# Folded linear chain: codebook weights, top-2 expert low-rank terms, per-item adapters

A Trainium2 kernel in raw Bass, and a series of changes to it. Each change is traced through the code, then its result is given.

A first phase folds the early layers into `e_hi` and `e_lo`, each value being kept as a high and a low part, and each call of `product` being three matmuls. Four groups of 512 tokens follow: three in a `Fori` loop and a last one unrolled. In each group the tensor engine runs `low_rank`, `x3_main`, `x3_close` and two `y_product` calls over the eight banks of `ps`, while the scalar engine makes the high parts and stores the output. The vector engine makes the low parts and the gating, gpsimd adds identity blocks and copies adapter columns, and the sync engine loads `xraw`, `raw` and `bs_raw`. Only semaphore counts order the engines; some counts start with a credit, so that the first uses of a buffer pass their waits.

## The inputs

The reference program's inputs, by name, type and shape:

~~~text
x: float32 [8, 256, 1024]
condB_codebook: float32 [8]
itok_B_0_7: int32 [8]
itok_B_0_23: int32 [8]
itok_B_0_15: int32 [8]
L0_cond_weight: float32 [1024, 1024]
L0_cond_scale_log: float32 [1024, 8, 1]
L0_cond_lora_A: float32 [64, 1024]
L0_cond_lora_B: float32 [1024, 64]
L1_cond_W: float32 [1024, 1024]
L1_cond_Wr: float32 [8, 1024]
L1_cond_A: float32 [8, 16, 1024]
L1_cond_B: float32 [8, 1024, 16]
L2_cond_W: float32 [1024, 1024]
L2_cond_b: float32 [1024]
L2_cond_lora_As: float32 [32, 1024, 16]
L2_cond_lora_Bs: float32 [32, 16, 1024]
L3_cond_weight: float32 [16, 1024, 1024]
~~~

## The kernel

This version passes the check below. Parts that the changes do not touch are left out, as marked.

~~~python
from contextlib import ExitStack
import concourse.bass as bass
from concourse import mybir
F32 = mybir.dt.float32
F32R = mybir.dt.float32r
I32 = mybir.dt.int32
ALU = mybir.AluOpType
ACT = mybir.ActivationFunctionType
AX_X = mybir.AxisListType.X
P = 128
D = 1024
KT = D // P
NB = 8
TB = 256
TG = 512
G = NB * TB // TG
NE = 8
R1 = 16
ER = NE * R1
R0 = 64
R2 = 16
NL = 8
U0 = D
UE = U0 + NB * R2
A0 = UE + R2
UO = A0 + ER + NE
EW = UO + R2
TW = ER + NE + R2
S1W = (UE - 0) // 3
S2W = 436
assert 3 * S1W == UE and 3 * S2W >= UO and 3 * S2W <= EW and S1W + P <= 512
RAW = 4
TILES = [("lora_b", 0), ("lora_a", 0), ("bcat", 0)]
for _k in range(KT):
    TILES += [("w2", _k), ("w1", _k)]
TILES += [("as", 0), ("a", 0)]
TILES += [("w1", KT + _k) for _k in range(2 * KT)]
NO_SPLIT = 2
LEVELS = NL - 1
BEATS = KT * LEVELS
def phase1_plan():
    plan, beat = [], 0
    def beats(n):
        nonlocal beat
        out = [("beat", b) for b in range(beat, min(beat + n, BEATS + LEVELS))]
        beat += len(out)
        return out
    for n in range(NO_SPLIT, len(TILES)):
# ... lines 49 to 57 left out
def chunk(q):
    return (0, q * S1W, S1W) if q < 3 else (1, (q - 3) * S2W, S2W)
def build(nc, x, cb, lang, id2, id3, w0, scale_log, lora_a, lora_bt, w1, wrt, at, bcat,
          w2t, b, las, lbs, w3t, y):
    plan = phase1_plan()
    with ExitStack() as ctx:
        def sb(name, shape, dt):
            return ctx.enter_context(nc.sbuf_tensor(name, shape, dt))
        def sem(name):
            return ctx.enter_context(nc.semaphore(name))
        e_hi = sb("e_hi", [P, KT, EW], F32R)
        e_lo = sb("e_lo", [P, KT, EW], F32R)
        with ExitStack() as early:
            w0_n = early.enter_context(nc.sbuf_tensor("w0_n", [P, KT, D], F32))
            w0_delta = early.enter_context(nc.sbuf_tensor("w0_delta", [P, KT, D], F32))
# ... lines 73 to 75 left out
        ring_lo = sb("ring_lo", [P, 4, 512], F32R)
        raw = sb("raw", [P, RAW, D], F32)
        xraw = sb("xraw", [P, 2, D], F32)
        tmp = sb("tmp", [P, 6, 512], F32)
# ... lines 80 to 107 left out
        ps = ctx.enter_context(nc.psum_tensor("ps", [P, 8, 512], F32))
# ... lines 109 to 119 left out
        s_w0t = [sem(f"s_w0_{t}") for t in range(KT)]
        s_raw = [sem(f"s_raw{i}") for i in range(RAW)]
        diag_done = sem("diag_done")
        hi_done = sem("hi_done")
# ... lines 124 to 142 left out
        s_zero = sem("s_zero")
        s_x = [sem(f"s_x{i}") for i in range(2)]
        s_w3 = [sem(f"s_w3_{i}") for i in range(RAW)]
        s_bs = sem("s_bs")
        x_hi_done = sem("x_hi_done")
        x_lo_done = sem("x_lo_done")
        x_used = sem("x_used")
        w3_diag = sem("w3_diag")
        w3_hi = sem("w3_hi")
        w3_lo = sem("w3_lo")
        ring_free = sem("ring_free")
        now_ready = sem("now_ready")
        bs_hi1 = sem("bs_hi1")
        bs_done = sem("bs_done")
        t_done = sem("t_done")
        gate = sem("gate")
        e_exp = sem("e_exp")
        g_done = sem("g_done")
        gt_mm = sem("gt_mm")
        gt_hi_done = sem("gt_hi_done")
        gt_done = sem("gt_done")
        h2_mm = sem("h2_mm")
        h2_tok_done = sem("h2_tok_done")
        h2t_mm = sem("h2t_mm")
        h2_hi_done = sem("h2_hi_done")
        h2_done = sem("h2_done")
        x3_mm = sem("x3_mm")
        x3_hi_done = sem("x3_hi_done")
        x3_done = sem("x3_done")
        y_mm = sem("y_mm")
        y_free = sem("y_free")
        y_out = [sem(f"y_out{i}") for i in range(4)]
        block = ctx.enter_context(nc.Block())
        def raw_use(n):
            return n % RAW, 16 * (n // RAW + 1)
        as_n = TILES.index(("as", 0))
        def as_extra(n):
            return 16 * (NB - 1) if n >= as_n and n % RAW == as_n % RAW else 0
        def diag_count(n):
            return sum(TILES[i][0] in ("w1", "w2") for i in range(n + 1))
        SET_RSCL, SET_END = 1, 23
        Y_BANKS = [[3, 4, 5, 6], [0, 2, 1, 7]]
        X_CREDIT, W3_CREDIT = 2, 2 * RAW
        GATE_STEPS, GATE_DV = 21, 14
        @block.sync
        def _(sp):
            sp.dma_start(ids_sb[0:1, 0, :], id2.rearrange("(o n) -> o n", o=1)).then_inc(s_ids, 16)
            sp.dma_start(ids_sb[0:1, 1, :], id3.rearrange("(o n) -> o n", o=1)).then_inc(s_ids, 16)
            def small(dst, src):
                sp.dma_start(dst, src).then_inc(s_small, 16)
            def load_raw(n):
                kind, t = TILES[n]
                slot, _ = raw_use(n)
                if n - RAW >= NO_SPLIT:
                    sp.wait_ge(lo_done, n - RAW - NO_SPLIT + 1)
                elif n >= RAW:
                    sp.wait_ge(delta_mm, 2 * KT)
                k = t % KT
                if kind == "lora_b":
                    sp.dma_start(raw[0:R0, slot, :], lora_bt).then_inc(s_raw[slot], 16)
                elif kind == "lora_a":
                    sp.dma_start(raw[0:R0, slot, :], lora_a).then_inc(s_raw[slot], 16)
                elif kind == "as":
                    for i in range(NB):
                        a = sp.value_load(ids_sb[0:1, 0, i:i + 1], min_val=0, max_val=las.shape[0] - 1)
                        sp.dma_start(raw[:, slot, i * P:(i + 1) * P],
                                     las[bass.ds(a, 1)].rearrange("a p c -> p (a c)")).then_inc(s_raw[slot], 16)
                else:
                    src = {"bcat": bcat, "a": at}.get(kind)
                    if src is None:
                        src = (w1 if kind == "w1" else w2t)[k * P:(k + 1) * P, :]
                    sp.dma_start(raw[:, slot, :], src).then_inc(s_raw[slot], 16)
            def load_w0(t):
                sp.dma_start(w0_n[:, t, :], w0[t * P:(t + 1) * P, :]).then_inc(s_w0t[t], 16)
            load_raw(0)
            load_raw(1)
            small(scl[:, :, :], scale_log)
            small(cbt[:, 0, :], cb.rearrange("(o n) -> o n", o=1).to_broadcast([P, NL]))
            small(lang_i[:, :], lang.rearrange("(o n) -> o n", o=1).to_broadcast([P, NB]))
            small(wr_raw[:, :, :], wrt)
            small(bias_col[:, :], b)
            load_raw(2)
            load_raw(3)
            load_w0(0)
            sp.wait_ge(s_ids, 32)
            w0_at = 1
            for n in range(4, len(TILES)):
                load_raw(n)
                if TILES[n][0] == "w1" and TILES[n][1] % 2 == 0 and w0_at < KT:
                    load_w0(w0_at)
                    w0_at += 1
            def load_x(g, i):
                sp.wait_ge(x_lo_done, 4 * g + i + 1)
                sp.dma_start(xraw[:, i % 2, :], x[bass.ds(g, 1), :, i * D:(i + 1) * D]
                             .rearrange("g p c -> p (g c)")).then_inc(s_x[i % 2], 16)
            def load_w3(g, j, k):
                slot = k % RAW
                a = sp.value_load(ids_sb[0:1, 1, bass.ds(2 * g + j, 1)], min_val=0,
                                  max_val=w3t.shape[0] - 1)
                sp.wait_ge(w3_lo, 2 * (16 * g + 8 * j + k + 1))
                sp.dma_start(raw[:, slot, :], w3t[bass.ds(a, 1), k * P:(k + 1) * P, :]
                             .rearrange("a p c -> p (a c)")).then_inc(s_w3[slot], 16)
            def load_bs(g):
                for j in range(2):
                    a = sp.value_load(ids_sb[0:1, 0, bass.ds(2 * g + j, 1)], min_val=0,
                                      max_val=lbs.shape[0] - 1)
                    sp.wait_ge(bs_done, 2 * g)
                    for c in range(3):
                        sp.dma_start(bs_raw[32 * c + R2 * j:32 * c + R2 * (j + 1), :],
                                     lbs[bass.ds(a, 1)].rearrange("a r c -> (a r) c")).then_inc(s_bs, 16)
            def group(g, last):
                load_bs(g)
                for k in range(KT):
                    load_w3(g, 0, k)
                if not last:
                    for i in range(4):
                        load_x(g + 1, i)
                for k in range(KT):
                    load_w3(g, 1, k)
            for i in range(4):
                load_x(0, i)
            with sp.Fori(0, G - 1) as g:
                group(g, False)
            group(G - 1, True)
        @block.gpsimd
        def _(pool):
            pool.memset(ident[:, :], 0.0).then_inc(s_ident, 1)
            pool.iota(iota_i[:, :], pattern=[[1, NE]], base=0, channel_multiplier=0).then_inc(s_iota, 1)
            pool.wait_ge(s_ident, 1)
            pool.affine_select(out=ident[:, :], in_=ident[:, :], compare_op=ALU.not_equal, fill=1.0, base=0,
                               pattern=[[-1, P]], channel_multiplier=1).then_inc(s_ident, 1)
            pool.memset(e_hi[:, :, UE:A0].bitcast(F32), 0.0).then_inc(s_zero, 1)
            pool.memset(e_lo[:, :, UE:A0].bitcast(F32), 0.0).then_inc(s_zero, 1)
            pool.memset(e_hi[:, :, UO:EW].bitcast(F32), 0.0).then_inc(s_zero, 1)
            pool.memset(e_lo[:, :, UO:EW].bitcast(F32), 0.0).then_inc(s_zero, 1)
            pool.memset(h2_tok[:, :, :], 0.0).then_inc(s_zero, 1)
            pool.wait_ge(s_ident, 2)
            def add_identity(n):
                kind, t = TILES[n]
                slot, landed = raw_use(n)
                d = raw[:, slot, (t % KT) * P:(t % KT + 1) * P]
                pool.wait_ge(s_raw[slot], landed + as_extra(n))
                pool.tensor_tensor(d, d, ident[:, :], ALU.add).then_inc(diag_done, 1)
            def make_n(j):
                if j == 0:
                    pool.wait_ge(s_set, SET_RSCL)
                pool.wait_ge(s_w0t[j], 16)
                pool.wait_ge(delta_out, 2 * (j + 1))
                pool.tensor_tensor(w0_n[:, j, :], w0_n[:, j, :], w0_delta[:, j, :], ALU.add).then_inc(n_done, 1)
                pool.wait_ge(n_done, 2 * j + 1)
                v = w0_n[:, j, :].rearrange("p (g c) -> p g c", g=NE)
                pool.tensor_tensor(v, v, rscl[:, j, :].unsqueeze(2).to_broadcast([P, NE, P]),
                                   ALU.mult).then_inc(n_done, 1)
            def ste(j):
                for h in range(2):
                    a, nn = lvl[j % 2][:, h, :], w0_n[:, j, h * 512:(h + 1) * 512]
                    pool.wait_ge(q_add, 14 * j + 12 + h + 1)
                    pool.tensor_tensor(a, a, nn, ALU.subtract).then_inc(q_ste, 1)
                    pool.wait_ge(q_ste, 4 * j + 2 * h + 1)
                    pool.tensor_tensor(a, a, nn, ALU.add).then_inc(q_ste, 1)
            def w0_identity(j):
                h, c = j * P // 512, j * P % 512
                d = acc[j % 2][:, h, c:c + P]
                pool.wait_ge(q_scaled, 2 * (j + 1))
                pool.tensor_tensor(d, d, ident[:, :], ALU.add).then_inc(q_diag, 1)
# ... lines 308 to 319 left out
            def now(g):
                pool.wait_ge(h2_mm, g)
                for j, at_col in ((0, UE), (1, UO)):
                    cols = bass.ds(U0 + R2 * j + 2 * R2 * g, R2)
                    pool.tensor_copy(e_hi[:, :, at_col:at_col + R2], e_hi[:, :, cols]).then_inc(now_ready, 1)
                    pool.tensor_copy(e_lo[:, :, at_col:at_col + R2], e_lo[:, :, cols]).then_inc(now_ready, 1)
                    pool.tensor_copy(br_now_hi[:, j, :], br_hi[:, cols]).then_inc(now_ready, 1)
                    pool.tensor_copy(br_now_lo[:, j, :], br_lo[:, cols]).then_inc(now_ready, 1)
            def w3_identity(g, j, k):
                slot = k % RAW
                d = raw[:, slot, k * P:(k + 1) * P]
                pool.wait_ge(s_w3[slot], 16 * (4 * g + 2 * j + k // RAW + 1))
                pool.tensor_tensor(d, d, ident[:, :], ALU.add).then_inc(w3_diag, 1)
            def group(g, last):
                for j in range(2):
                    for k in range(KT):
                        w3_identity(g, j, k)
                        if j == 0 and k == 5 and not last:
                            now(g + 1)
# ... lines 339 to 344 left out
        def _(act):
# ... lines 346 to 396 left out
                    act.activation(w0_hi[:, j - 1, :].rearrange("p (h c) -> p h c", h=2),
                                   acc[(j - 1) % 2][:, :, :], ACT.Copy).then_inc(q_hi, 1)
            def evac(q):
                step, c0, w = chunk(q)
                for m in range(KT):
                    act.wait_ge(bank_done, KT * q + m + 1)
                    ins = act.activation(e_hi[:, m, c0:c0 + w], ps[:, m, 0:w], ACT.Copy)
                    if step == 0 and m < 3:
                        ins.then_inc(ev_hi, 1)
                        ins = act.activation(br_hi[:, c0 + m * P:c0 + (m + 1) * P], ps[:, m, w:w + P], ACT.Copy)
                    ins.then_inc(ev_hi, 1)
            act.wait_ge(s_set, SET_END)
            for kind, n in plan:
                if kind == "split":
                    split_hi(n)
                elif kind == "beat":
                    beat(n)
                else:
                    evac(n)
            def split_x(g, i):
                act.wait_ge(s_x[i % 2], 16 * (2 * g + i // 2 + 1))
                act.activation(x_hi[:, 2 * i:2 * i + 2, :], xraw[:, i % 2, :].rearrange("p (c t) -> p c t", c=2),
                               ACT.Copy).then_inc(x_hi_done, 1)
            def split_w3(g, j, k):
                act.wait_ge(w3_diag, 16 * g + 8 * j + k + 1)
                for h in range(2):
                    old = 2 * k + h - 4
                    done = (2 * KT - 2) * (2 * g + j)
                    if old >= 0:
                        act.wait_ge(ring_free, done + (2 * KT - 2) + old + 1)
                    elif old < -2:
                        act.wait_ge(ring_free, done + (2 * KT - 2) + old + 3)
                    else:
                        act.wait_ge(y_mm, 4 * (2 * g + j) + 2 * (old + 3))
                    act.activation(ring_hi[:, (2 * k + h) % 4, :], raw[:, k % RAW, h * 512:(h + 1) * 512],
                                   ACT.Copy).then_inc(w3_hi, 1)
            def y_evac(g, j):
                for i in range(4):
                    n = 8 * g + 4 * j + i
                    h, t = divmod(i, 2)
                    act.wait_ge(y_mm, 4 + n + 1)
                    act.wait_ge(y_out[i], 16 * (2 * g + j))
                    act.activation(tmp[:, i, :], ps[:, Y_BANKS[j][2 * t + h], :], ACT.Copy).then_inc(y_free, 1)
                    act.wait_ge(y_free, KT + n + 1)
                    act.dma_start(y[bass.ds(4 * g + 2 * j + t, 1), :, h * 512:(h + 1) * 512]
                                  .rearrange("t p c -> p (t c)"), tmp[:, i, :]).then_inc(y_out[i], 16)
            def group(g, last):
                split_w3(g, 0, 0)
                split_w3(g, 0, 1)
                act.wait_ge(gate, GATE_STEPS * g + GATE_DV)
                act.activation(gw[:, 1, :], gw[:, 0, :], ACT.Exp).then_inc(e_exp, 1)
                act.wait_ge(s_bs, 96 * (g + 1))
                act.wait_ge(x3_mm, KT * g)
                for h in range(2):
                    act.activation(bs_half[h], bs_raw[:, h * 512:(h + 1) * 512], ACT.Copy).then_inc(bs_hi1, 1)
                act.wait_ge(gt_mm, g + 1)
                act.activation(gt_hi, ps[:, 7, :], ACT.Copy).then_inc(gt_hi_done, 1)
                act.wait_ge(h2_mm, g + 1)
                for j in range(2):
                    src = ps[:, 5 + j, 0:2 * TW].rearrange("p (t c) -> p t c", t=2)
                    src = src[:, :, 0:R2] if j == 0 else src[:, :, TW - R2:TW]
                    act.activation(h2_tok[:, 2 * j:2 * j + 2, R2 * j:R2 * (j + 1)], src, ACT.Copy,
                                   scale=2.0).then_inc(h2_tok_done, 1)
                act.wait_ge(h2t_mm, g + 1)
                act.activation(h2_k[0:32, :], ps[0:32, 7, :], ACT.Copy).then_inc(h2_hi_done, 1)
                act.activation(h2_k[32:64, :], ps[0:32, 7, :], ACT.Copy).then_inc(h2_hi_done, 1)
                for m in range(KT):
                    act.wait_ge(x3_mm, KT * g + m + 1)
                    act.activation(x3_hi[:, m, :], ps[:, m % 5, :], ACT.Identity,
                                   bias=bias_col[:, m:m + 1]).then_inc(x3_hi_done, 1)
                for k in range(2, KT):
                    split_w3(g, 0, k)
                    if k >= 4 and not last:
                        if k == 4:
                            act.wait_ge(x_used, g + 1)
                        split_x(g + 1, k - 4)
                split_w3(g, 1, 0)
                split_w3(g, 1, 1)
                y_evac(g, 0)
                for k in range(2, KT):
                    split_w3(g, 1, k)
                y_evac(g, 1)
            act.sem_inc(y_free, KT)
            for i in range(4):
                split_x(0, i)
            with act.Fori(0, G - 1) as g:
                group(g, False)
            group(G - 1, True)
            for i in range(4):
                act.wait_ge(y_out[i], 16 * 2 * G)
        @block.vector
        def _(dve):
            steps = [0]
            def link(ins):
                steps[0] += 1
                ins.then_inc(s_set, 1)
                dve.wait_ge(s_set, steps[0])
            dve.wait_ge(s_exp, 1)
            link(dve.reciprocal(rscl[:, :, :], scl[:, :, :]))
            raw_cb, cbn, neg, t = cbt[:, 0, :], cbt[:, 1, :], cbt[:, 2, :], cbt[:, 3, 0:LEVELS]
            link(dve.tensor_scalar(neg, raw_cb, -1.0, None, ALU.mult))
            link(dve.tensor_tensor(neg, neg, raw_cb, ALU.max))
            link(dve.tensor_reduce(cbs[:, 0:1], neg, AX_X, ALU.max))
            link(dve.tensor_scalar(cbs[:, 1:2], cbs[:, 0:1], 1e-8, None, ALU.max))
            link(dve.reciprocal(cbs[:, 2:3], cbs[:, 1:2]))
            link(dve.tensor_scalar(cbn, raw_cb, cbs[:, 2:3], None, ALU.mult))
            link(dve.tensor_tensor(t, cbn[:, 0:LEVELS], cbn[:, 1:NL], ALU.add))
            link(dve.tensor_scalar(t, t, 0.5, None, ALU.mult))
            def s(i):
                return thr[:, i:i + 1]
            def tt(i):
                return cbt[:, 3, i:i + 1]
            link(dve.tensor_copy(s(3), tt(3)))
            link(dve.tensor_tensor(s(1), tt(1), s(3), ALU.min))
            link(dve.tensor_tensor(s(5), tt(5), s(3), ALU.max))
            link(dve.tensor_tensor(s(0), tt(0), s(1), ALU.min))
            link(dve.tensor_tensor(s(6), tt(6), s(5), ALU.max))
            link(dve.tensor_tensor(s(2), tt(2), s(3), ALU.min))
            link(dve.tensor_tensor(s(2), s(2), s(1), ALU.max))
            link(dve.tensor_tensor(s(4), tt(4), s(3), ALU.max))
            link(dve.tensor_tensor(s(4), s(4), s(5), ALU.min))
            link(dve.tensor_tensor(dif[:, 0:LEVELS], cbn[:, 1:NL], cbn[:, 0:LEVELS], ALU.subtract))
            dve.wait_ge(s_iota, 1)
            link(dve.tensor_copy(iota_f[:, :], iota_i[:, :]))
            link(dve.tensor_copy(lang_f[:, :], lang_i[:, :]))
            link(dve.tensor_tensor(lbias[:, :, :], iota_f[:, :].unsqueeze(1).to_broadcast([P, NB, NE]),
                                   lang_f[:, :].unsqueeze(2).to_broadcast([P, NB, NE]), ALU.is_equal))
            link(dve.tensor_scalar(lbias[:, :, :], lbias[:, :, :], 5.0, None, ALU.mult))
            assert steps[0] == SET_END, steps[0]
            def minus(out, whole, hi):
                return dve.tensor_tensor(out, whole, hi.bitcast(F32), ALU.subtract)
            def split_lo(n):
# ... lines 529 to 552 left out
                if n == len(TILES) - 1:
                    dve.wait_ge(lo_done, n - NO_SPLIT + 1)
                    dve.sem_inc(w3_lo, W3_CREDIT)
            def beat(b):
                j, level = divmod(b, LEVELS)
# ... lines 558 to 571 left out
                        ins.then_inc(q_acc, 1)
                if level == 1 and j > 0:
                    p = j - 1
                    for h in range(2):
                        dve.wait_ge(q_ste, 4 * p + 2 * (h + 1))
                        for c in range(4):
                            cols = slice(c * P, (c + 1) * P)
                            ins = dve.scalar_tensor_tensor(
                                out=acc[p % 2][:, h, cols], in0=lvl[p % 2][:, h, cols],
                                scalar=scl[:, p, 4 * h + c:4 * h + c + 1],
                                in1=w0_delta[:, p, h * 512 + c * P:h * 512 + (c + 1) * P],
                                op0=ALU.mult, op1=ALU.add)
                        ins.then_inc(q_scaled, 1)
                if level == 5 and j > 0:
                    p = j - 1
                    dve.wait_ge(q_hi, j)
                    v = w0_hi[:, p, :].rearrange("p (h c) -> p h c", h=2)
                    minus(w0_lo[:, p, :].rearrange("p (h c) -> p h c", h=2), acc[p % 2][:, :, :],
                          v).then_inc(q_lo, 1)
            def evac(q):
                step, c0, w = chunk(q)
                for m in range(KT):
                    extra = 3 if step else min(m, 3)
                    base = (KT + 3) * min(q, 3) + KT * max(q - 3, 0)
                    brs = step == 0 and m < 3
                    dve.wait_ge(ev_hi, base + m + 1 + (min(m, 3) if step == 0 else 0) + (1 if brs else 0))
                    ins = minus(e_lo[:, m, c0:c0 + w], ps[:, m, 0:w], e_hi[:, m, c0:c0 + w])
                    if brs:
                        cols = slice(c0 + m * P, c0 + (m + 1) * P)
                        ins = minus(br_lo[:, cols], ps[:, m, w:w + P], br_hi[:, cols])
                    ins.then_inc(ev_lo, 1)
            for kind, n in plan:
                if kind == "split":
                    split_lo(n)
                elif kind == "beat":
                    beat(n)
                else:
                    evac(n)
            dve.wait_ge(q_lo, KT)
            dve.wait_ge(ev_lo, 6 * KT)
            dve.sem_inc(x_lo_done, X_CREDIT)
            def split_x(g, i):
                dve.wait_ge(x_hi_done, 4 * g + i + 1)
                minus(x_lo[:, 2 * i:2 * i + 2, :], xraw[:, i % 2, :].rearrange("p (c t) -> p c t", c=2),
                      x_hi[:, 2 * i:2 * i + 2, :]).then_inc(x_lo_done, 1)
            def split_w3(g, j, k):
                for h in range(2):
                    n = 32 * g + 16 * j + 2 * k + h
                    dve.wait_ge(w3_hi, n + 1)
                    s4 = (2 * k + h) % 4
                    minus(ring_lo[:, s4, :], raw[:, k % RAW, h * 512:(h + 1) * 512],
                          ring_hi[:, s4, :]).then_inc(w3_lo, 1)
            def gating(g):
                n = [0]
                def step(ins):
                    n[0] += 1
                    ins.then_inc(gate, 1)
                    dve.wait_ge(gate, GATE_STEPS * g + n[0])
                def tile(j, c0, c1):
                    return ps[:, 5 + j, 0:2 * TW].rearrange("p (t c) -> p t c", t=2)[:, :, c0:c1]
                h0 = [R2, 0]
                dve.wait_ge(t_done, g + 1)
                for j in range(2):
                    bias = lbias[:, bass.ds(2 * g + j, 1), :].to_broadcast([P, 2, NE])
                    step(dve.tensor_tensor(lg[:, 2 * j:2 * j + 2, :], tile(j, h0[j] + ER, h0[j] + ER + NE),
                                           bias, ALU.add))
                io = iota_f[:, :].unsqueeze(1).to_broadcast([P, 4, NE])
                for i in range(2):
                    if i == 1:
                        step(dve.scalar_tensor_tensor(out=lg[:, :, :], in0=oh[:, 0, :, :], scalar=-3.0e38,
                                                      in1=lg[:, :, :], op0=ALU.mult, op1=ALU.add))
                    step(dve.tensor_reduce(mx[:, i, :], lg[:, :, :], AX_X, ALU.max))
                    step(dve.tensor_tensor(oh[:, 2, :, :], lg[:, :, :],
                                           mx[:, i, :].unsqueeze(2).to_broadcast([P, 4, NE]), ALU.is_equal))
                    step(dve.scalar_tensor_tensor(out=oh[:, 2, :, :], in0=oh[:, 2, :, :], scalar=-float(NE),
                                                  in1=io, op0=ALU.mult, op1=ALU.add))
                    step(dve.tensor_reduce(mx[:, 2 + i, :], oh[:, 2, :, :], AX_X, ALU.min))
                    step(dve.tensor_tensor(oh[:, i, :, :], oh[:, 2, :, :],
                                           mx[:, 2 + i, :].unsqueeze(2).to_broadcast([P, 4, NE]), ALU.is_equal))
                step(dve.tensor_tensor(gw[:, 0, :], mx[:, 1, :], mx[:, 0, :], ALU.subtract))
                assert n[0] == GATE_DV
                dve.wait_ge(e_exp, g + 1)
                step(dve.tensor_scalar(gw[:, 2, :], gw[:, 1, :], 1.0, None, ALU.add))
# ... lines 655 to 669 left out
            def group(g, last):
                split_w3(g, 0, 0)
                split_w3(g, 0, 1)
                gating(g)
                for h in range(2):
                    dve.wait_ge(bs_hi1, 2 * g + h + 1)
                    v = bs_half[h][32:64, :]
                    minus(v, bs_raw[32:64, h * 512:(h + 1) * 512], v).then_inc(bs_done, 1)
                dve.wait_ge(gt_hi_done, g + 1)
                minus(gt_lo, ps[:, 7, :], gt_hi).then_inc(gt_done, 1)
                dve.wait_ge(h2_hi_done, 2 * (g + 1))
                minus(h2_k[64:96, :], ps[0:32, 7, :], h2_k[0:32, :]).then_inc(h2_done, 1)
                for m in range(KT):
                    dve.wait_ge(x3_hi_done, KT * g + m + 1)
                    dve.scalar_tensor_tensor(out=x3_lo[:, m, :], in0=ps[:, m % 5, :], scalar=bias_col[:, m:m + 1],
                                             in1=x3_hi[:, m, :].bitcast(F32), op0=ALU.add,
                                             op1=ALU.subtract).then_inc(x3_done, 1)
                for k in range(2, KT):
                    split_w3(g, 0, k)
                    if k >= 4 and not last:
                        split_x(g + 1, k - 4)
                for k in range(KT):
                    split_w3(g, 1, k)
# ... lines 693 to 698 left out
        def _(pe):
            def product(out, a, b_, start, stop, **kw):
                pe.matmul(out, a[0], b_[0], start=start, stop=False, **kw)
                pe.matmul(out, a[0], b_[1], start=False, stop=False, **kw)
                return pe.matmul(out, a[1], b_[0], start=False, stop=stop, **kw)
# ... lines 704 to 749 left out
            def low_rank(g):
                pe.wait_ge(now_ready, 8 * (g + 1))
                pe.wait_ge(y_free, KT * g + 4)
                for k in range(KT):
                    if k % 2 == 0:
                        pe.wait_ge(x_lo_done, X_CREDIT + 4 * g + k // 2 + 1)
                    for t in range(4):
                        j = t // 2
# ... lines 758 to 760 left out
                        ins = product(ps[:, 5 + j, (t % 2) * TW:(t % 2 + 1) * TW],
                                      (x_hi[:, k, cols], x_lo[:, k, cols]), rhs,
                                      k == 0 and t % 2 == 0, k == KT - 1, skip_group_check=True)
                ins.then_inc(t_done, 1)
            def x3_main(g, m):
                if m < 3:
                    pe.wait_ge(y_free, KT * g + 5 + m)
                if m >= 5:
                    pe.wait_ge(x3_done, KT * g + m - 4)
                for k in range(KT):
                    cols = slice(m * P, (m + 1) * P)
                    ins = product(ps[:, m % 5, :], (e_hi[:, k, cols], e_lo[:, k, cols]),
                                  (x_hi[:, k, :], x_lo[:, k, :]), k == 0, False, skip_group_check=True)
                if m == KT - 1:
                    ins.then_inc(x_used, 1)
            def x3_close(g, m):
                cols = slice(m * P, (m + 1) * P)
                product(ps[:, m % 5, :], (br_hi[:, cols], br_lo[:, cols]), (gt_hi, gt_lo), False, False,
                        skip_group_check=True)
                ins = pe.matmul(ps[:, m % 5, :], bs_half[m // 4][:, (m % 4) * P:(m % 4 + 1) * P], h2_k[:, :],
                                start=False, stop=True, skip_group_check=True)
                ins.then_inc(x3_mm, 1)
            def turn_g(g):
                pe.wait_ge(g_done, 4 * (g + 1))
                pe.wait_ge(y_free, KT * g + 8)
                for t in range(4):
                    ins = pe.transpose(ps[:, 7, t * P:(t + 1) * P], g_tok[:, t, :], ident[:, :])
                ins.then_inc(gt_mm, 1)
            def h2_add(g):
                pe.wait_ge(gt_done, g + 1)
                for t in range(4):
                    j = t // 2
                    c0 = (t % 2) * TW + (0, TW - R2)[j]
                    cols = slice(t * P, (t + 1) * P)
                    ins = product(ps[:, 5 + j, c0:c0 + R2], (gt_hi[:, cols], gt_lo[:, cols]),
                                  (br_now_hi[:, j, :], br_now_lo[:, j, :]), False, True, skip_group_check=True)
                ins.then_inc(h2_mm, 1)
            def turn_h2(g):
                pe.wait_ge(h2_tok_done, 2 * (g + 1))
                for t in range(4):
                    ins = pe.matmul(ps[0:32, 7, t * P:(t + 1) * P], h2_tok[:, t, :], ident[:, :],
                                    start=True, stop=True)
                ins.then_inc(h2t_mm, 1)
            def y_product(g, j):
                banks = Y_BANKS[j]
                for k in range(KT):
                    if j == 0:
                        pe.wait_ge(x3_done, KT * g + max(k + 1, 5))
                    for h in range(2):
                        pe.wait_ge(w3_lo, W3_CREDIT + 32 * g + 16 * j + 2 * k + h + 1)
                        s4 = (2 * k + h) % 4
                        for t in range(2):
                            cols = slice((2 * j + t) * P, (2 * j + t + 1) * P)
                            ins = product(ps[:, banks[2 * t + h], :], (x3_hi[:, k, cols], x3_lo[:, k, cols]),
                                          (ring_hi[:, s4, :], ring_lo[:, s4, :]), k == 0, k == KT - 1,
                                          skip_group_check=True)
                            if k == KT - 1:
                                ins.then_inc(y_mm, 1)
                        if k < KT - 1:
                            ins.then_inc(ring_free, 1)
            def group(g):
                low_rank(g)
                x3_main(g, 0)
                x3_main(g, 1)
                turn_g(g)
                x3_main(g, 2)
                h2_add(g)
                x3_main(g, 3)
                turn_h2(g)
                x3_main(g, 4)
                pe.wait_ge(h2_done, g + 1)
                pe.wait_ge(bs_done, 2 * (g + 1))
                for m in range(5):
                    x3_close(g, m)
                for m in range(5, KT):
                    x3_main(g, m)
                    x3_close(g, m)
                y_product(g, 0)
                y_product(g, 1)
            pe.wait_ge(s_ident, 2)
            pe.wait_ge(ev_lo, 6 * KT)
            with pe.Fori(0, G - 1) as g:
                group(g)
            group(G - 1)
def kernel(**inputs):
    import numpy as np
    import concourse.bacc as bacc
    from concourse import mybir as mb
    from concourse.bass_utils import run_bass_kernel_spmd
    a = {k: np.asarray(v) for k, v in inputs.items()}
    arrays = {
        "x_t": a["x"].reshape(G, TG, KT, P).transpose(0, 3, 2, 1).reshape(G, P, KT * TG),
        "codebook": a["condB_codebook"],
        "language": a["itok_B_0_7"],
        "adapter2": a["itok_B_0_23"],
        "adapter3": a["itok_B_0_15"],
        "w0": a["L0_cond_weight"],
        "scale_log": a["L0_cond_scale_log"].reshape(KT, P, NE).transpose(1, 0, 2),
        "lora_a": a["L0_cond_lora_A"],
        "lora_b_t": a["L0_cond_lora_B"].T,
        "w1": a["L1_cond_W"],
        "wr_t": a["L1_cond_Wr"].T.reshape(KT, P, NE).transpose(1, 0, 2),
        "a_t": a["L1_cond_A"].reshape(ER, KT, P).transpose(2, 1, 0).reshape(P, KT * ER),
        "b_cat": a["L1_cond_B"].transpose(1, 0, 2).reshape(KT, P, ER).transpose(1, 0, 2).reshape(P, KT * ER),
        "w2_t": a["L2_cond_W"].T,
        "bias2": a["L2_cond_b"].reshape(KT, P).T,
        "as2": a["L2_cond_lora_As"].reshape(-1, KT, P, R2).transpose(0, 2, 1, 3).reshape(-1, P, KT * R2),
        "bs2": a["L2_cond_lora_Bs"],
        "w3_t": a["L3_cond_weight"].transpose(0, 2, 1),
    }
    arrays = {k: np.ascontiguousarray(v) for k, v in arrays.items()}
    nc = bacc.Bacc("TRN2", target_bir_lowering=False, num_devices=1, dynamic_dma_scratch_size=512)
    aps = [nc.dram_tensor(k, v.shape, mb.dt.from_np(v.dtype), kind="ExternalInput").ap()
           for k, v in arrays.items()]
    y = nc.dram_tensor("y", (NB * TB // P, P, D), mb.dt.float32, kind="ExternalOutput").ap()
# ... lines 876 to 879 left out
~~~

## The check

Each version is built for the chip and then run in the instruction-level simulator with its race detector on. The run must end, and the outputs must be finite and agree with the reference within bounds. A version can fail by a data race (a PSUM bank conflict among them), a semaphore race, a deadlock, NaN or inf, wrong values, a read of memory that it has not written, or a refusal by the build. The simulator fills memory that was never written with NaN and refuses most reads of bytes that still belong to an earlier tile.

## Change 1, to the kernel above

~~~diff
--- before.py
+++ after.py
@@ -181,7 +181,7 @@
         def diag_count(n):
             return sum(TILES[i][0] in ("w1", "w2") for i in range(n + 1))
         SET_RSCL, SET_END = 1, 23
-        Y_BANKS = [[3, 4, 5, 6], [0, 2, 1, 7]]
+        Y_BANKS = [[3, 4, 5, 6], [0, 1, 2, 7]]
         X_CREDIT, W3_CREDIT = 2, 2 * RAW
         GATE_STEPS, GATE_DV = 21, 14
         @block.sync
~~~

The second list of `Y_BANKS` becomes `[0, 1, 2, 7]`, which swaps the PSUM banks that two of the four products with `j == 1` use. Two things are to be checked: whether the bank that `x3_main` overwrites for each `m < 3` is the one whose `y_evac` read its `y_free` wait counts, and whether `y_mm` counts each bank complete before `y_evac` reads it.

In `y_evac`, `h, t = divmod(i, 2)` and the bank is `Y_BANKS[j][2 * t + h]`, so i = 0, 1, 2, 3 take list positions 0, 2, 1, 3. With `[0, 1, 2, 7]` the reads for `j == 1` go to banks 0, 2, 1, 7. With the credit of `KT`, read i of group g - 1 leaves `y_free` at 8g + 5 + i.

`x3_main(g, 1)` waits for `KT * g + 5 + m`, that is 8g + 6, and then overwrites bank 1. That count covers banks 0 and 2. Bank 1 is read by i = 2, which raises 8g + 7. For group 1 the wait passes at 14 and the read ends at 15; the wait for all eight, in `turn_g`, comes later. The tensor engine can write bank 1 while the scalar engine copies it into `tmp[:, 2, :]`, a collision that the Trainium skill's PSUM page says the hardware does not arbitrate.

`y_product` visits (h, t) in the same order and writes `banks[2 * t + h]`, so product n and read n still share a bank and `y_mm` holds.

Verdict: it fails with a data race.

Result: the version failed with a data race.

~~~text
PsumBankConflict: PSUM bank conflict (core 0): PE WRITE(ps) and the earlier Activation READ(ps) both use PSUM bank 1, partitions 0-31, and nothing orders them: the earlier instruction is Activation instruction #299 and engine PE is only synchronized with Activation instructions through #297. Two engines may not access one 2048-byte PSUM bank within the same 32-partition quadrant at the same time, reads included and whether or not their bytes overlap (here partitions 0-127 on Activation and 0-127 on PE): the bank is one single-ported RAM per partition and the hardware does not arbitrate. On trn2 the NEFF runs to completion and NRT reports TRAINIUM_NC_ERROR_TYPE_PSUM_COLLISION (NRT_EXEC_COMPLETED_WITH_ERR, code 1004), a colliding read can return corrupted data and a colliding Activation or DVE write is mostly dropped; measured for every pairing of a PE write, an Activation read or write and a DVE read or write in one block, clean across quadrants and across banks. Order the two with a semaphore wait, or put them on different banks. (neuron-cc's scheduler fences such pairs, in a pass concourse does not run; Tile serializes the accesses to each PSUM bank.)
[cut]
~~~

## Change 2, to the kernel above

~~~diff
--- before.py
+++ after.py
@@ -805,7 +805,7 @@
                 banks = Y_BANKS[j]
                 for k in range(KT):
                     if j == 0:
-                        pe.wait_ge(x3_done, KT * g + max(k + 1, 5))
+                        pe.wait_ge(x3_done, KT * g + k + 1)
                     for h in range(2):
                         pe.wait_ge(w3_lo, W3_CREDIT + 32 * g + 16 * j + 2 * k + h + 1)
                         s4 = (2 * k + h) % 4
~~~

In `y_product` with `j == 0`, the wait on `x3_done` asks for `k + 1` pieces of the group instead of at least five. Two things are to be checked: whether the `x3_hi` and `x3_lo` reads of banks 3 and 4 of `ps` end before `y_product` first writes those banks, and whether `x3_hi[:, k, :]` and `x3_lo[:, k, :]` are complete before step `k` reads them.

`Y_BANKS[0]` is `[3, 4, 5, 6]`, so step k = 0 of `y_product(g, 0)` opens bank 3 with its first product. Bank 3 holds piece m = 3 of `ps[:, m % 5, :]`, read by the scalar engine into `x3_hi[:, 3, :]` and then by the vector engine into `x3_lo[:, 3, :]`, which takes `x3_done` to 8g + 4. Bank 4 is free at 8g + 5.

The tensor engine's earlier waits on `x3_done` stand in `x3_main` for m = 5, 6, 7 and ask for 8g + 1, 8g + 2 and 8g + 3. The new wait at k = 0 asks for 8g + 1, already met. The `w3_lo` wait of that step needs a piece of `split_w3(g, 0, 0)`, which the vector engine makes before `gating(g)`. Nothing therefore orders the write of bank 3 behind the scalar engine's read for m = 3, and two engines can be in one bank.

The operands are in order: piece k raises `x3_done` to 8g + k + 1 after its `x3_hi_done` wait, so step k reads finished data. The overwritten bank decides.

Verdict: it fails with a data race.

Result: the version failed with a data race.

~~~text
PsumBankConflict: PSUM bank conflict (core 0): PE WRITE(ps) and the earlier Activation READ(ps) both use PSUM bank 3, partitions 0-31, and nothing orders them: the earlier instruction is Activation instruction #250 and engine PE is only synchronized with Activation instructions through #249. Two engines may not access one 2048-byte PSUM bank within the same 32-partition quadrant at the same time, reads included and whether or not their bytes overlap (here partitions 0-127 on Activation and 0-127 on PE): the bank is one single-ported RAM per partition and the hardware does not arbitrate. On trn2 the NEFF runs to completion and NRT reports TRAINIUM_NC_ERROR_TYPE_PSUM_COLLISION (NRT_EXEC_COMPLETED_WITH_ERR, code 1004), a colliding read can return corrupted data and a colliding Activation or DVE write is mostly dropped; measured for every pairing of a PE write, an Activation read or write and a DVE read or write in one block, clean across quadrants and across banks. Order the two with a semaphore wait, or put them on different banks. (neuron-cc's scheduler fences such pairs, in a pass concourse does not run; Tile serializes the accesses to each PSUM bank.)
[cut]
~~~

## Change 3, to the kernel above

~~~diff
--- before.py
+++ after.py
@@ -182,7 +182,7 @@
             return sum(TILES[i][0] in ("w1", "w2") for i in range(n + 1))
         SET_RSCL, SET_END = 1, 23
         Y_BANKS = [[3, 4, 5, 6], [0, 2, 1, 7]]
-        X_CREDIT, W3_CREDIT = 2, 2 * RAW
+        X_CREDIT, W3_CREDIT, BS_CREDIT, Y_CREDIT = 2, 2 * RAW, 2, 16
         GATE_STEPS, GATE_DV = 21, 14
         @block.sync
         def _(sp):
@@ -246,7 +246,7 @@
                 for j in range(2):
                     a = sp.value_load(ids_sb[0:1, 0, bass.ds(2 * g + j, 1)], min_val=0,
                                       max_val=lbs.shape[0] - 1)
-                    sp.wait_ge(bs_done, 2 * g)
+                    sp.wait_ge(bs_done, 2 * (g + 1))
                     for c in range(3):
                         sp.dma_start(bs_raw[32 * c + R2 * j:32 * c + R2 * (j + 1), :],
                                      lbs[bass.ds(a, 1)].rearrange("a r c -> (a r) c")).then_inc(s_bs, 16)
@@ -435,7 +435,7 @@
                     n = 8 * g + 4 * j + i
                     h, t = divmod(i, 2)
                     act.wait_ge(y_mm, 4 + n + 1)
-                    act.wait_ge(y_out[i], 16 * (2 * g + j))
+                    act.wait_ge(y_out[i], Y_CREDIT + 16 * (2 * g + j))
                     act.activation(tmp[:, i, :], ps[:, Y_BANKS[j][2 * t + h], :], ACT.Copy).then_inc(y_free, 1)
                     act.wait_ge(y_free, KT + n + 1)
                     act.dma_start(y[bass.ds(4 * g + 2 * j + t, 1), :, h * 512:(h + 1) * 512]
@@ -446,7 +446,7 @@
                 act.wait_ge(gate, GATE_STEPS * g + GATE_DV)
                 act.activation(gw[:, 1, :], gw[:, 0, :], ACT.Exp).then_inc(e_exp, 1)
                 act.wait_ge(s_bs, 96 * (g + 1))
-                act.wait_ge(x3_mm, KT * g)
+                act.wait_ge(t_done, g + 1)
                 for h in range(2):
                     act.activation(bs_half[h], bs_raw[:, h * 512:(h + 1) * 512], ACT.Copy).then_inc(bs_hi1, 1)
                 act.wait_ge(gt_mm, g + 1)
@@ -478,12 +478,14 @@
                 y_evac(g, 1)
             act.sem_inc(y_free, KT)
             for i in range(4):
+                act.sem_inc(y_out[i], Y_CREDIT)
+            for i in range(4):
                 split_x(0, i)
             with act.Fori(0, G - 1) as g:
                 group(g, False)
             group(G - 1, True)
             for i in range(4):
-                act.wait_ge(y_out[i], 16 * 2 * G)
+                act.wait_ge(y_out[i], Y_CREDIT + 16 * 2 * G)
         @block.vector
         def _(dve):
             steps = [0]
@@ -610,6 +612,7 @@
             dve.wait_ge(q_lo, KT)
             dve.wait_ge(ev_lo, 6 * KT)
             dve.sem_inc(x_lo_done, X_CREDIT)
+            dve.sem_inc(bs_done, BS_CREDIT)
             def split_x(g, i):
                 dve.wait_ge(x_hi_done, 4 * g + i + 1)
                 minus(x_lo[:, 2 * i:2 * i + 2, :], xraw[:, i % 2, :].rearrange("p (c t) -> p c t", c=2),
~~~

Starting credits are added to `bs_done` and `y_out` with several waits raised to match, and the wait before the `bs_half` copies moves from `x3_mm` to `t_done`. Two things are to be checked: whether the tensor engine's remaining waits put both `bs_half` subtractions of the group before `x3_close`, and whether every `y_out` wait still proves that the earlier store from `tmp[:, i, :]` has landed.

`dve.sem_inc(bs_done, BS_CREDIT)` adds 2 before group 0, so `pe.wait_ge(bs_done, 2 * (g + 1))` passes at 2 + 2g, without group g's subtractions. The line above, `pe.wait_ge(h2_done, g + 1)`, remains. The `h2_k[64:96, :]` subtraction that raises it is queued behind both `bs_half` subtractions, with the `gt_lo` subtraction between. So `h2_done` puts both halves before `x3_close`. The moved wait on `t_done` follows every earlier `x3_close` in tensor order, and the `gate` wait above it already needed `t_done`.

Each `y_out[i]` gets 16 from the credit and 16 per store. Before `y_evac(g, j)` rewrites `tmp[:, i, :]`, 2g + j stores have used it, and the wait asks 16 + 16(2g + j), so the credit cannot stand in for a store. The final wait asks 16 + 128 = 144, all eight stores. `load_bs(g)` likewise asks the credit plus the 2g subtractions that read the old `bs_raw`.

Verdict: it passes the check.

Result: the version passed the check.

## Change 4, on top of change 3

~~~diff
--- before.py
+++ after.py
@@ -832,7 +832,7 @@
                 turn_h2(g)
                 x3_main(g, 4)
                 pe.wait_ge(h2_done, g + 1)
-                pe.wait_ge(bs_done, 2 * (g + 1))
+                pe.wait_ge(bs_done, BS_CREDIT + 2 * (g + 1))
                 for m in range(5):
                     x3_close(g, m)
                 for m in range(5, KT):
~~~

The tensor engine's wait on `bs_done` before `x3_close` is raised by `BS_CREDIT`. Two things are to be checked: whether the vector engine's credit plus its two increments per group reach the new count without needing work that waits on this `x3_close`, and whether that count means that both halves of `bs_half` for group `g` are written.

After the credit of 2, `bs_done` rises once per `h` in each group, so the second subtraction of group g takes it to 2 + 2(g + 1): 4, 6, 8 and 10 for the four groups, exactly the new counts. Those subtractions wait for `bs_hi1`, which the scalar engine raises after `gate`, `s_bs` and `t_done`. `low_rank(g)` raises `t_done` earlier on the tensor queue, and `load_bs(g)` asks 2(g + 1), the credit plus earlier groups only. Moreover `pe.wait_ge(h2_done, g + 1)` stands one line above, and the vector engine queues the subtraction behind `h2_done` after both `bs_half` subtractions. The raised wait thus needs no work that was not already demanded, and none that follows this `x3_close`.

Before group g's subtractions the count is 2 + 2g, and after the first it is 2g + 3. The value 2g + 4 therefore needs both `h == 0` and `h == 1`. Each subtraction follows `dve.wait_ge(bs_hi1, 2 * g + h + 1)`, so the scalar engine's copy of that half was written first.

Verdict: it passes the check.

Result: the version passed the check.

## Change 5, to the kernel above

~~~diff
--- before.py
+++ after.py
@@ -446,7 +446,7 @@
                 act.wait_ge(gate, GATE_STEPS * g + GATE_DV)
                 act.activation(gw[:, 1, :], gw[:, 0, :], ACT.Exp).then_inc(e_exp, 1)
                 act.wait_ge(s_bs, 96 * (g + 1))
-                act.wait_ge(x3_mm, KT * g)
+                act.wait_ge(t_done, g + 1)
                 for h in range(2):
                     act.activation(bs_half[h], bs_raw[:, h * 512:(h + 1) * 512], ACT.Copy).then_inc(bs_hi1, 1)
                 act.wait_ge(gt_mm, g + 1)
~~~

Before the scalar engine copies `bs_raw` into `bs_half`, its wait on `x3_mm` is replaced by a wait on `t_done` at `g + 1`. Two things are to be checked: whether `t_done` at that count proves that the previous group's `x3_close` reads of `bs_half` have ended, and whether `low_rank(g)` can raise `t_done` without anything that the scalar engine issues after this wait.

`bs_half` is read in `x3_close`, by the matmul that raises `x3_mm`. On the tensor engine all eight `x3_close` calls of group g - 1 stand before `low_rank(g)`, whose last product raises `t_done` to g + 1. The Trainium skill's TensorE page states that matmuls start and end in program order, so at g + 1 those eight reads have ended, and the copies may overwrite both halves. In group 0 there is no earlier `x3_close`, and `t_done` at 1 still follows `low_rank(0)`.

`low_rank(g)` waits for `now_ready`, for `y_free` at 8g + 4, and for `x_lo_done`. The fourth read of `y_evac(g - 1, 0)` brings `y_free` to 8g + 4, and the scalar engine issues it in the previous group. Three lines above the new wait stands the wait on `gate` at `GATE_STEPS * g + GATE_DV`. Those gate steps come after `dve.wait_ge(t_done, g + 1)` at the head of `gating(g)`. The scalar engine therefore reaches the new wait only when `t_done` is already at g + 1, and the wait cannot hold up its own producer.

Verdict: it passes the check.

Result: the version passed the check.

## Change 6, on top of change 4

~~~diff
--- before.py
+++ after.py
@@ -446,7 +446,7 @@
                 act.wait_ge(gate, GATE_STEPS * g + GATE_DV)
                 act.activation(gw[:, 1, :], gw[:, 0, :], ACT.Exp).then_inc(e_exp, 1)
                 act.wait_ge(s_bs, 96 * (g + 1))
-                act.wait_ge(t_done, g + 1)
+                act.wait_ge(x3_mm, KT * g)
                 for h in range(2):
                     act.activation(bs_half[h], bs_raw[:, h * 512:(h + 1) * 512], ACT.Copy).then_inc(bs_hi1, 1)
                 act.wait_ge(gt_mm, g + 1)
~~~

The scalar engine's wait before the `bs_half` copies goes from `t_done` at `g + 1` to `x3_mm` at `KT * g`. Two things are to be checked: whether `x3_mm` at `KT * g` proves that all `x3_close` reads of `bs_half` in the previous group have ended, and whether the `gate` and `s_bs` waits suffice for the copies in group 0, where that count is zero.

`x3_mm` is raised by the last matmul of `x3_close`, the very one that reads `bs_half[m // 4]`. There are eight per group, m = 0 to 7, so `KT * g` is reached when `x3_close(g - 1, 7)` completes. Matmuls complete in program order, so all reads of both halves in group g - 1 have ended before the copies start. The tensor engine issued them before `low_rank(g)`, and they need nothing that the scalar engine does after this wait.

In group 0 the count is 0 and the wait passes at once. The wait on `gate` at 14 stands before it. Every step of `gating(0)` follows `dve.wait_ge(t_done, g + 1)`, so the copies still come after `low_rank(0)`, itself behind `pe.wait_ge(ev_lo, 6 * KT)`. No `x3_close` has read `bs_half` yet. `s_bs` at 96 is six loads of 16, the three row blocks for each of two adapters, so `bs_raw` has fully landed before it is copied. The waits on `bs_done`, credit included, are as in the version it starts from.

Verdict: it passes the check.

Result: the version passed the check.
